# Transformer block: self-attention, cross-attention and gated feed-forward with layer norms

A Trainium2 kernel in raw Bass, and a series of changes to it. Each change is traced through the code, then its result is given.

The kernel runs two sequences per turn of a hardware loop, and the four compute engines walk the same step list `ORDER`, each with its own share of the steps. PE does the matrix products and transposes into PSUM, with the operands of the loop's products split into high and low halves. The scalar engine makes most of the high halves, the exponentials and the gelu; the vector engine makes the low halves, maxima, statistics and residuals; Pool scales the probabilities and normalises rows; the sync engine loads and stores. Weights and context are first staged in `arena`, which later holds queries, keys, values, `probs` and other working tiles. Semaphores that only rise, with waits computed from the turn and the step's index, order all engines.

## The inputs

The reference program's inputs, by name, type and shape:

~~~text
x: float32 [32, 256, 256]
ctx_768: float32 [32, 120, 192]
L0_xattn_wq1: float32 [256, 1024]
L0_xattn_wk1: float32 [256, 1024]
L0_xattn_wv1: float32 [256, 1024]
L0_xattn_wo1: float32 [1024, 256]
L0_xattn_bo1: float32 [256]
L0_xattn_g1: float32 [256]
L0_xattn_b1: float32 [256]
L0_xattn_wq2: float32 [256, 1024]
L0_xattn_wk2: float32 [192, 1024]
L0_xattn_wv2: float32 [192, 1024]
L0_xattn_wo2: float32 [1024, 256]
L0_xattn_bo2: float32 [256]
L0_xattn_g2: float32 [256]
L0_xattn_b2: float32 [256]
L0_xattn_w_ff1: float32 [256, 2048]
L0_xattn_b_ff1: float32 [2048]
L0_xattn_w_ff2: float32 [1024, 256]
L0_xattn_b_ff2: float32 [256]
L0_xattn_g3: float32 [256]
L0_xattn_b3: float32 [256]
~~~

## The kernel

This version passes the check below.

~~~python
from contextlib import ExitStack
import concourse.bass as bass
from concourse import mybir
ALU = mybir.AluOpType
ACT = mybir.ActivationFunctionType
AX = mybir.AxisListType
F32, F16, F32R, I32 = mybir.dt.float32, mybir.dt.float16, mybir.dt.float32r, mybir.dt.int32
P = 128
HEADS, DH = 16, 64
PAIRS = HEADS // 2
EPS = 1e-5
SLOTS = 2
BOUND = 14
Q_SHIFT = 18
C_SHIFT = 22
FLOOR = 2.0 ** -20
EXPONENT = 0x7F800000
WEIGHTS = ["wq1", "wk1", "wv1", "wo1", "wq2", "wk2", "wv2", "wo2", "ff1"]
COL = {n: i for i, n in enumerate(WEIGHTS + ["ctx", "h1", "h2", "h3", "b1", "b2", "b3"])}
NCOL = 16
def make_order():
    A, B = 0, 1
    order = [("stats", A, 1), ("stats", B, 1), ("turn", A, 1)]
    order += [("proj", A, "q1", 0), ("proj", A, "k1", 0), ("scores", 0), ("exp", 0), ("scores", 1), ("exp", 1),
              ("proj", A, "q1", 1), ("proj", A, "k1", 1), ("turn", B, 1)]
    def proj(s, *names):
        return [("proj", s, n[:2], int(n[2])) for n in names]
    def out(s, n):
        return [("out", s, n, 0), ("out", s, n, 1), ("stats", s, n + 1)]
    fills = {
        0: proj(A, "v10", "v12"), 1: proj(A, "q12", "k12"), 2: proj(A, "q13", "k13"), 3: proj(A, "v11", "v13"),
        4: proj(B, "q10", "k10"), 5: proj(B, "q11", "k11"), 6: proj(B, "v10", "v12"), 7: proj(B, "q12", "k12"),
        8: proj(B, "q13", "k13"), 9: out(A, 1), 10: proj(B, "v11", "v13"),
        11: [("ctx", A), ("turn", A, 2)], 12: proj(A, "k20", "q20"), 13: proj(A, "v20", "q21"),
        14: proj(A, "k21", "q22"), 15: proj(A, "v21", "q23"), 16: [("ctx", B)] + proj(B, "k20"),
        17: out(B, 1), 18: proj(B, "v20"), 19: [("turn", B, 2)] + proj(B, "q20"), 20: proj(B, "q21", "v21"),
        21: proj(B, "k21"), 22: proj(B, "q22"), 23: proj(B, "q23"), 25: out(A, 2), 27: [("turn", A, 3)],
    }
    last = 4 * PAIRS - 1
    for p in range(last + 1):
        order.append(("norm", p))
        if p + 2 <= last:
            order.append(("scores", p + 2))
        order += fills.get(p, [])
        order.append(("turn_probs", p))
        if p + 2 <= last:
            order.append(("exp", p + 2))
        order.append(("split_probs", p))
        if p >= 1:
            order.append(("mix", p - 1))
    order.append(("mix", last))
    order += out(B, 2)
    def feed(s):
        steps = []
        for j in range(8 + 2):
            if j < 8:
                steps.append(("ff1", s, j))
            if j >= 2:
                steps.append(("ff2", s, j - 2))
        return steps + [("finish", s)]
    return order + feed(A) + [("turn", B, 3)] + feed(B)
ORDER = make_order()
IN_GROUPS = ("turn", "proj", "ctx", "mix", "out", "ff1")
GROUP = {step: i for i, step in enumerate(x for x in ORDER if x[0] in IN_GROUPS)}
NGROUP = len(GROUP)
HIGH = {step: i for i, step in enumerate(x for x in ORDER if x[0] in ("proj", "mix"))}
NHIGH = len(HIGH)
STATS = {step[1:]: i for i, step in enumerate(x for x in ORDER if x[0] == "stats")}
TURNS = {step[1:]: i for i, step in enumerate(x for x in ORDER if x[0] == "turn")}
CTXS = {step[1]: i for i, step in enumerate(x for x in ORDER if x[0] == "ctx")}
TILES = {step[1:]: i for i, step in enumerate(x for x in ORDER if x[0] == "ff1")}
NPAIR = 4 * PAIRS
NLN = len(STATS)
NTILE = len(TILES)
assert NGROUP % 2 == 0 and NPAIR % 2 == 0 and NTILE % 4 == 0
def of_pair(p):
    return p // PAIRS % 2, p // (2 * PAIRS) + 1, p % PAIRS
def units(p):
    return [2 * p, 2 * p + 1] if p < 2 * PAIRS else [2 * PAIRS + p]
NUNIT = units(NPAIR - 1)[-1] + 1
assert NUNIT % 4 == 0
def bass_xattn_block(nc, x, ctx, w, g, b, bo, b_ff1, out):
    NB, S, D = x.shape
    SK, DC = ctx.shape[1], ctx.shape[2]
    DA = HEADS * DH
    FF = w["ff2"].shape[0]
    KT, TT, AT = D // P, S // P, DA // P
    FT = FF // P
    KC = DC // 2
    TURNS_OF_LOOP = NB // SLOTS
    SCALE = DH ** -0.5
    assert D == 256 and S == 256 and SK <= P and KC <= P and AT == PAIRS and FT == 8
    with ExitStack() as stack:
        def sb(name, shape, dt):
            return stack.enter_context(nc.sbuf_tensor(name, shape, dt))
        def sem(name):
            return stack.enter_context(nc.semaphore(name))
        kp = {n: KC if n in ("wk2", "wv2") else P for n in WEIGHTS}
        shape = {n: [2, AT, D] if n in ("wo1", "wo2") else [2, 2, 2 * FF] if n == "ff1" else [2, 2, DA] for n in WEIGHTS}
        wsb = {n: sb(n, [P] + shape[n], F16) for n in WEIGHTS}
        w2sb = [sb(f"w2_{i}", [P, FT, D], F32R) for i in ("high", "low")]
        ident = sb("ident", [P, P], F32)
        ones = sb("ones", [NCOL, P], F32)
        half = sb("half", [P, TT], F32)
        bias_rows = sb("bias_rows", [P, 3, D], F32)
        NVEC = 3 * 2 * KT + 2 * FT
        vec_rows = sb("vec_rows", [NVEC, P], F32)
        vecs = sb("vecs", [P, NVEC], F32)
        gains = vecs[:, 0:6 * KT].rearrange("p (i c k) -> p i c k", i=3, c=2)
        ffb = vecs[:, 6 * KT:NVEC]
        gains_s = sb("gains_s", [P, 3, 2, KT], F32)
        ffb_a = sb("ffb_a", [P, FT], F32)
        largest = sb("largest", [P, NCOL], F32)
        top = sb("top", [NCOL, 1], F32)
        diag = sb("diag", [NCOL, NCOL], F32)
        bound = sb("bound", [P, NCOL], F32)
        power = sb("power", [P, NCOL], F32)
        up = sb("up", [P, NCOL], F32)
        down = sb("down", [P, NCOL], F32)
        sc = sb("sc", [P, 12], F32)
        score_scale = {1: sc[:, 0:1], 2: sc[:, 1:2]}
        score_minus = {1: sc[:, 2:3], 2: sc[:, 3:4]}
        out_scale = {1: sc[:, 4:5], 2: sc[:, 5:6]}
        ff_scale = sc[:, 6:7]
        ff_up = sc[:, 7:8]
        part = sc[:, 8:12]
        ARENA = 85 * 256
        arena = sb("arena", [P, ARENA], F32)
        taken = [0]
        def carve(words):
            at = taken[0]
            taken[0] += words
            return arena[:, at:at + words]
        qkv = {}
        for s in range(SLOTS):
            qkv[s, "q"] = carve(AT * S).bitcast(F16).rearrange("p (i m n) -> p i m n", i=2, m=AT)
            qkv[s, "k"] = carve(AT * S).bitcast(F16).rearrange("p (i m n) -> p i m n", i=2, m=AT)
            qkv[s, "v"] = carve(TT * DA).bitcast(F16).rearrange("p (i t n) -> p i t n", i=2, t=TT)
        mixed = carve(AT * S).bitcast(F16).rearrange("p (i m n) -> p i m n", i=2, m=AT)
        probs = carve(2 * 2 * TT * S).rearrange("p (r h t k) -> p r h t k", r=2, h=2, t=TT)
        probsT = carve(4 * 512).bitcast(F16).rearrange("p (r i n) -> p r i n", r=4, i=2)
        gelu = carve(2 * S).rearrange("p (r n) -> p r n", r=2)
        gated = carve(2 * S).rearrange("p (r n) -> p r n", r=2)
        h32 = carve(KT * S).rearrange("p (k n) -> p k n", k=KT)
        hT = [carve(KT * S).bitcast(F16).rearrange("p (i k n) -> p i k n", i=2, k=KT) for _ in range(SLOTS)]
        c32 = carve(2 * SK).rearrange("p (k n) -> p k n", k=2)
        cT = [carve(2 * SK).bitcast(F16).rearrange("p (i k n) -> p i k n", i=2, k=2) for _ in range(SLOTS)]
        arena_words = taken[0]
        inner = [sb(f"inner_{i}", [P, 4, S], F32R) for i in ("high", "low")]
        xin = [sb(f"xin{s}", [P, TT, D], F32) for s in range(SLOTS)]
        xres = [sb(f"xres{s}", [P, TT, D], F32) for s in range(SLOTS)]
        xhat = [sb(f"xhat{s}", [P, TT, D], F32) for s in range(SLOTS)]
        stat6 = sb("stat6", [P, TT, 6], F32)
        moments = [sb(f"moments{s}", [P, TT, 2], F32) for s in range(SLOTS)]
        spread = [sb(f"spread{s}", [P, 2, TT], F32) for s in range(SLOTS)]
        cin = [sb(f"cin{s}", [P, DC], F32) for s in range(SLOTS)]
        peak = sb("peak", [P, 2, 4], F32)
        shift = sb("shift", [P, 2, 4], F32)
        total = sb("total", [P, 2, 4], F32)
        share = sb("share", [P, 2, 4], F32)
        score_ps = stack.enter_context(nc.psum_tensor("score_ps", [P, 2, 2, 512], F32))
        probsT_ps = stack.enter_context(nc.psum_tensor("probsT_ps", [P, 2, 512], F32))
        group_ps = stack.enter_context(nc.psum_tensor("group_ps", [P, 2, 512], F32))
        small_in = sem("small_in")
        staged = {n: sem(f"staged_{n}") for n in WEIGHTS + ["ff2", "ctx"]}
        const_ready = sem("const_ready")
        w2_ready = sem("w2_ready")
        setup = sem("setup")
        largest_ready = sem("largest_ready")
        vecs_turned = sem("vecs_turned")
        turned = sem("turned")
        diag_ready = sem("diag_ready")
        spread_out = sem("spread_out")
        scales_ready = sem("scales_ready")
        w_high = sem("w_high")
        w_ready = sem("w_ready")
        pool_past = sem("pool_past")
        dve_past = sem("dve_past")
        x_loaded = [sem(f"x_loaded{s}") for s in range(SLOTS)]
        c_loaded = [sem(f"c_loaded{s}") for s in range(SLOTS)]
        stored = [sem(f"stored{s}") for s in range(SLOTS)]
        stat_step = sem("stat_step")
        stats_ready = sem("stats_ready")
        root_step = sem("root_step")
        xhat_ready = sem("xhat_ready")
        x_biased = [sem(f"x_biased{s}") for s in range(SLOTS)]
        group_full = sem("group_full")
        group_done = sem("group_done")
        group_high = sem("group_high")
        h_high = sem("h_high")
        h_ready = sem("h_ready")
        c_high = sem("c_high")
        c_ready = sem("c_ready")
        scores_full = sem("scores_full")
        peak_ready = sem("peak_ready")
        shift_ready = sem("shift_ready")
        exp_done = sem("exp_done")
        share_ready = sem("share_ready")
        probs_ready = sem("probs_ready")
        probsT_full = sem("probsT_full")
        probsT_high = sem("probsT_high")
        probsT_ready = sem("probsT_ready")
        gelu_done = sem("gelu_done")
        gated_ready = sem("gated_ready")
        inner_high = sem("inner_high")
        inner_ready = sem("inner_ready")
        ff2_full = sem("ff2_full")
        result_ready = sem("result_ready")
        SMALL = 10
        x_view = x.rearrange("n (t p) d -> n p t d", p=P)
        out_view = out.rearrange("n (t p) d -> n p t d", p=P)
        stage, at = {}, 0
        for n in ["ff2", "wq1", "wk1", "wv1", "wo1", "wq2", "wk2", "wv2", "ff1"]:
            words = 16 * FF // 4 if n == "ff1" else 8 * DA // 4
            stage[n] = arena[:, at:at + words]
            at += words
        stage["wo2"] = stage["ff2"]
        assert max(at + 4 * DC, arena_words) <= ARENA
        view = {n: w[n].rearrange("(k p) n -> p k n", p=kp.get(n, P)) for n in WEIGHTS + ["ff2"]}
        LOADS = ["ff2", "wq1", "wk1", "wv1", "wo1", "wq2", "wk2", "wv2", "ff1", "wo2"]
        ctx_all = arena[:, at:at + 4 * DC].rearrange("p (n d) -> p n d", n=4)
        CCH = NB // 4
        ctx_max = sb("ctx_max", [P, CCH], F32)
        ctx_seen = sem("ctx_seen")
        def st(n):
            return stage[n].rearrange("p (k n) -> p k n", k=view[n].shape[1])
        def weight(n, i, k, a, z):
            return wsb[n][0:kp[n], i, k, a:z]
        THREE = ((0, 0), (0, 1), (1, 0))
        def proj_place(kind, s, j, bank, i):
            if kind in ("q1", "k1", "q2"):
                return qkv[s, kind[0]][:, i, 2 * j:2 * j + 2, :], bank.rearrange("p (m n) -> p m n", m=2), Q_SHIFT
            if kind == "v1":
                return qkv[s, "v"][:, i, j // 2, j % 2 * 512:j % 2 * 512 + 512], bank, Q_SHIFT
            if kind == "k2":
                return (qkv[s, "k"][:, i, 4 * j:4 * j + 4, 0:SK],
                        bank[:, 0:4 * SK].rearrange("p (m n) -> p m n", m=4), C_SHIFT)
            return qkv[s, "v"][0:SK, i, 0, j * 512:j * 512 + 512], bank[0:SK], C_SHIFT
        block = stack.enter_context(nc.Block())
        @block.sync
        def _(sp):
            for i in range(3):
                for c, v in enumerate((g[i], b[i])):
                    at = (2 * i + c) * KT
                    sp.dma_start(vec_rows[at:at + KT, :], v.rearrange("(k p) -> k p", p=P)).then_inc(small_in, 16)
                sp.dma_start(bias_rows[:, i, :], bo[i].partition_broadcast(P)).then_inc(small_in, 16)
            sp.dma_start(vec_rows[6 * KT:NVEC, :], b_ff1.rearrange("(m p) -> m p", p=P)).then_inc(small_in, 16)
            def load(turn):
                for s in range(SLOTS):
                    sp.dma_start(xin[s][:], x_view[turn * SLOTS + s]).then_inc(x_loaded[s], 16)
                    sp.dma_start(cin[s][0:SK, :], ctx[turn * SLOTS + s]).then_inc(c_loaded[s], 16)
            load(0)
            for s in range(SLOTS):
                sp.sem_inc(stored[s], 16)
            for n in LOADS:
                if n == "wo2":
                    sp.wait_ge(w2_ready, 2)
                sp.dma_start(st(n)[0:kp.get(n, P)], view[n]).then_inc(staged[n], 16)
                if n == "ff2":
                    for c in range(CCH):
                        if c:
                            sp.wait_ge(ctx_seen, c)
                        sp.dma_start(ctx_all[0:SK], ctx[4 * c:4 * c + 4].rearrange("n s d -> s n d")).then_inc(staged["ctx"], 16)
            def store(turn):
                for s in range(SLOTS):
                    sp.wait_ge(result_ready, turn * SLOTS + s + 1 + SLOTS)
                    sp.dma_start(out_view[turn * SLOTS + s], xres[s][:]).then_inc(stored[s], 16)
            with sp.Fori(0, TURNS_OF_LOOP - 1) as turn:
                for s in range(SLOTS):
                    sp.wait_ge(x_biased[s], turn * 3 + 1)
                    sp.dma_start(xin[s][:], x_view[turn * SLOTS + SLOTS + s]).then_inc(x_loaded[s], 16)
                for s in range(SLOTS):
                    sp.wait_ge(group_full, turn * NGROUP + GROUP["ctx", s] + 1)
                    sp.dma_start(cin[s][0:SK, :], ctx[turn * SLOTS + SLOTS + s]).then_inc(c_loaded[s], 16)
                store(turn)
            store(TURNS_OF_LOOP - 1)
            for s in range(SLOTS):
                sp.wait_ge(stored[s], 16 * TURNS_OF_LOOP + 16)
        @block.gpsimd
        def _(pool):
            nc.gpsimd.memset(ones[:], 1.0).then_inc(const_ready, 1)
            nc.gpsimd.memset(half[:], -0.5).then_inc(const_ready, 1)
            nc.gpsimd.memset(largest[:], 0.0).then_inc(const_ready, 1)
            nc.gpsimd.memset(ident[:], 0.0).then_inc(const_ready, 1)
            pool.wait_ge(const_ready, 4)
            nc.gpsimd.affine_select(out=ident[:], in_=ident[:], compare_op=ALU.not_equal, fill=1.0, base=0,
                                    pattern=[[-1, P]], channel_multiplier=1).then_inc(const_ready, 1)
            pool.wait_ge(const_ready, 5)
            pool.wait_ge(small_in, 16 * SMALL)
            def norm_rows(turn, s, n):
                i = STATS[s, n]
                pool.wait_ge(stats_ready, turn * NLN + i + 1 + 1)
                pool.sem_inc(pool_past, 1)
                nc.gpsimd.tensor_scalar(spread[s][:, 0, :], moments[s][:, :, 1], EPS, None, ALU.add).then_inc(root_step, 1)
                pool.wait_ge(root_step, turn * (2 * NLN) + 2 * i + 1)
                nc.gpsimd.tensor_tensor(spread[s][:, 1, :], spread[s][:, 0, :], half[:], ALU.pow).then_inc(root_step, 1)
                pool.wait_ge(root_step, turn * (2 * NLN) + 2 * i + 2)
                pool.sem_inc(pool_past, 1)
                rows = xin[s] if n == 1 else xres[s]
                for t in range(TT):
                    nc.gpsimd.tensor_scalar(xhat[s][:, t, :], rows[:, t, :], moments[s][:, t, 0:1], spread[s][:, 1, t:t + 1],
                                            ALU.subtract, ALU.mult).then_inc(xhat_ready, 1)
                pool.wait_ge(xhat_ready, turn * (TT * NLN) + TT * (i + 1))
                if n == 1:
                    pool.wait_ge(stored[s], turn * 16 + 16)
                ins = nc.gpsimd.tensor_tensor(xres[s][:], rows[:], bias_rows[:, n - 1:n, :].to_broadcast([P, TT, D]), ALU.add)
                ins.then_inc(x_biased[s], 1)
            def normalise(turn, p):
                _, a, _ = of_pair(p)
                K = S if a == 1 else SK
                pool.wait_ge(share_ready, turn * NPAIR + p + 1)
                pool.sem_inc(pool_past, 1)
                for h in range(2):
                    for t in range(TT):
                        rows = probs[:, p % 2, h, t, 0:K]
                        nc.gpsimd.tensor_scalar(rows, rows, share[:, p % 2, 2 * h + t:2 * h + t + 1], 2.0 ** BOUND,
                                                ALU.mult, ALU.mult).then_inc(probs_ready, 1)
            with pool.Fori(0, TURNS_OF_LOOP) as turn:
                for step in ORDER:
                    if step[0] == "stats":
                        norm_rows(turn, *step[1:])
                    elif step[0] == "norm":
                        normalise(turn, step[1])
        @block.scalar
        def _(act):
            act.wait_ge(scales_ready, 1)
            for n in WEIGHTS:
                act.wait_ge(staged[n], 16)
                nc.scalar.activation(wsb[n][0:kp[n], 0], st(n)[0:kp[n]], ACT.Copy, scale=up[0:kp[n], COL[n]:COL[n] + 1]).then_inc(w_high, 1)
            def group(turn, step):
                act.wait_ge(group_full, turn * NGROUP + GROUP[step] + 1)
                return group_ps[:, GROUP[step] % 2, :]
            def h_halves(turn, s, n):
                act.wait_ge(group_done, turn * NGROUP + GROUP["turn", s, n] + 1 + 2)
                nc.scalar.activation(hT[s][:, 0], h32[:], ACT.Copy).then_inc(h_high, 1)
            def c_halves(turn, s):
                act.wait_ge(group_done, turn * NGROUP + GROUP["ctx", s] + 1 + 2)
                nc.scalar.activation(cT[s][0:KC, 0], c32[0:KC], ACT.Copy).then_inc(c_high, 1)
            def proj(turn, step):
                _, s, kind, j = step
                bank = group(turn, step)
                dst, src, shift_bits = proj_place(kind, s, j, bank, 0)
                nc.scalar.activation(dst, src, ACT.Copy, scale=2.0 ** -shift_bits).then_inc(group_high, 1)
            def exponentials(turn, p):
                _, a, _ = of_pair(p)
                K = S if a == 1 else SK
                act.wait_ge(shift_ready, turn * NPAIR + p + 1)
                if p >= 2:
                    act.wait_ge(probsT_full, turn * NUNIT + units(p - 2)[-1] + 1)
                for h in range(2):
                    for t in range(TT):
                        i = 2 * h + t
                        ins = nc.scalar.activation(probs[:, p % 2, h, t, 0:K], score_ps[:, p % 2, h, t * K:t * K + K], ACT.Exp,
                                                   scale=score_scale[a], bias=shift[:, p % 2, i:i + 1],
                                                   accum_out=total[:, p % 2, i:i + 1])
                ins.then_inc(exp_done, 1)
            def probs_high(turn, p):
                K = S if p < 2 * PAIRS else SK
                R = P if p < 2 * PAIRS else SK
                for u in units(p):
                    act.wait_ge(probsT_full, turn * NUNIT + u + 1)
                    nc.scalar.activation(probsT[0:R, u % 4, 0, :], probsT_ps[0:R, u % 2, :], ACT.Copy).then_inc(probsT_high, 1)
            def mix(turn, step):
                _, _, j = of_pair(step[1])
                bank = group(turn, step)
                nc.scalar.activation(mixed[:, 0, j, :], bank[:, 0:S], ACT.Copy, scale=2.0 ** -BOUND).then_inc(group_high, 1)
            def gate(turn, step):
                _, s, j = step
                bank = group(turn, step)
                nc.scalar.activation(gelu[:, j % 2, :], bank[:, S:2 * S], ACT.Gelu, scale=ff_scale,
                                     bias=ffb[:, FT + j:FT + j + 1]).then_inc(gelu_done, 1)
            with act.Fori(0, TURNS_OF_LOOP) as turn:
                for step in ORDER:
                    if step[0] == "turn":
                        h_halves(turn, *step[1:])
                    elif step[0] == "ctx":
                        c_halves(turn, step[1])
                    elif step[0] == "proj":
                        proj(turn, step)
                    elif step[0] == "exp":
                        exponentials(turn, step[1])
                    elif step[0] == "split_probs":
                        probs_high(turn, step[1])
                    elif step[0] == "mix":
                        mix(turn, step)
                    elif step[0] == "ff1":
                        gate(turn, step)
        @block.vector
        def _(dve):
            count = [0]
            def link(ins):
                count[0] += 1
                ins.then_inc(setup, 1)
                dve.wait_ge(setup, count[0])
            dve.wait_ge(staged["ff2"], 16)
            nc.vector.tensor_copy(w2sb[0][:], st("ff2")).then_inc(w2_ready, 1)
            dve.wait_ge(w2_ready, 1)
            nc.vector.tensor_tensor(w2sb[1][:], st("ff2"), w2sb[0][:].bitcast(F32), ALU.subtract).then_inc(w2_ready, 1)
            dve.wait_ge(w2_ready, 2)
            dve.wait_ge(const_ready, 5)
            for c in range(CCH):
                dve.wait_ge(staged["ctx"], 16 * (c + 1))
                nc.vector.tensor_reduce(ctx_max[0:SK, c:c + 1], ctx_all[0:SK], AX.XY, ALU.max, apply_absolute_value=True).then_inc(ctx_seen, 1)
            dve.wait_ge(ctx_seen, CCH)
            link(nc.vector.tensor_reduce(largest[0:SK, COL["ctx"]:COL["ctx"] + 1], ctx_max[0:SK], AX.X, ALU.max))
            dve.wait_ge(vecs_turned, 1)
            link(nc.vector.tensor_copy(vecs[:], group_ps[:, 1, 0:NVEC]))
            for i in range(3):
                for c, n in enumerate(("h", "b")):
                    k = COL[f"{n}{i + 1}"]
                    link(nc.vector.tensor_reduce(largest[:, k:k + 1], gains[:, i, c, :], AX.X, ALU.max, apply_absolute_value=True))
            for n in WEIGHTS:
                dve.wait_ge(staged[n], 16)
                link(nc.vector.tensor_reduce(largest[0:kp[n], COL[n]:COL[n] + 1], st(n)[0:kp[n]], AX.XY, ALU.max, apply_absolute_value=True))
            dve.sem_inc(largest_ready, 1)
            dve.wait_ge(turned, 1)
            link(nc.vector.tensor_reduce(top[:], group_ps[0:NCOL, 0, 0:P], AX.X, ALU.max))
            nc.vector.tensor_scalar(diag[:], ident[0:NCOL, 0:NCOL], top[:, 0:1], None, ALU.mult).then_inc(diag_ready, 1)
            dve.wait_ge(spread_out, 1)
            link(nc.vector.tensor_copy(bound[:], group_ps[:, 1, 0:NCOL]))
            h, hb = COL["h1"], COL["b1"]
            link(nc.vector.tensor_tensor(bound[:, h:h + 3], bound[:, h:h + 3], bound[:, hb:hb + 3], ALU.add))
            link(nc.vector.tensor_scalar(bound[:, h:h + 3], bound[:, h:h + 3], float(D) ** 0.5, None, ALU.mult))
            link(nc.vector.tensor_scalar(bound[:], bound[:], FLOOR, None, ALU.max))
            link(nc.vector.tensor_scalar(power[:].bitcast(I32), bound[:].bitcast(I32), EXPONENT, None, ALU.bitwise_and))
            link(nc.vector.reciprocal(up[:], power[:]))
            link(nc.vector.tensor_scalar(up[:], up[:], 2.0 ** (BOUND - 1), None, ALU.mult))
            link(nc.vector.tensor_scalar(down[:], power[:], 2.0 ** (1 - BOUND), None, ALU.mult))
            def times(dst, one, two, factor):
                link(nc.vector.scalar_tensor_tensor(dst, one, factor, two, ALU.mult, ALU.mult))
            def d(n):
                return down[:, COL[n]:COL[n] + 1]
            def u(n):
                return up[:, COL[n]:COL[n] + 1]
            times(part[:, 0:1], d("h1"), d("wq1"), 2.0 ** Q_SHIFT)
            times(part[:, 1:2], d("h1"), d("wk1"), 2.0 ** Q_SHIFT)
            times(score_scale[1], part[:, 0:1], part[:, 1:2], SCALE)
            times(part[:, 2:3], d("h2"), d("wq2"), 2.0 ** Q_SHIFT)
            times(part[:, 3:4], d("ctx"), d("wk2"), 2.0 ** C_SHIFT)
            times(score_scale[2], part[:, 2:3], part[:, 3:4], SCALE)
            for a in (1, 2):
                link(nc.vector.tensor_scalar(score_minus[a], score_scale[a], -1.0, None, ALU.mult))
            times(part[:, 0:1], d("h1"), d("wv1"), 2.0 ** Q_SHIFT)
            times(out_scale[1], part[:, 0:1], d("wo1"), 1.0)
            times(part[:, 1:2], d("ctx"), d("wv2"), 2.0 ** C_SHIFT)
            times(out_scale[2], part[:, 1:2], d("wo2"), 1.0)
            times(ff_scale, d("h3"), d("ff1"), 1.0)
            times(ff_up, u("h3"), u("ff1"), 1.0)
            link(nc.vector.tensor_scalar(ffb_a[:], ffb[:, 0:FT], ff_up, None, ALU.mult))
            for i in range(3):
                link(nc.vector.tensor_scalar(gains_s[:, i], gains[:, i], u(f"h{i + 1}"), None, ALU.mult))
            dve.sem_inc(scales_ready, 1)
            for i, n in enumerate(WEIGHTS):
                dve.wait_ge(w_high, i + 1)
                nc.vector.scalar_tensor_tensor(wsb[n][0:kp[n], 1], st(n)[0:kp[n]], up[0:kp[n], COL[n]:COL[n] + 1], wsb[n][0:kp[n], 0],
                                               ALU.mult, ALU.subtract).then_inc(w_ready, 1)
            dve.sem_inc(group_done, 2)
            dve.sem_inc(probsT_ready, 2)
            dve.sem_inc(result_ready, SLOTS)
            dve.sem_inc(stats_ready, 1)
            def group(turn, step):
                dve.wait_ge(group_full, turn * NGROUP + GROUP[step] + 1)
                return group_ps[:, GROUP[step] % 2, :]
            def stats(turn, s, n):
                i = STATS[s, n]
                if n == 1:
                    dve.wait_ge(x_loaded[s], turn * 16 + 16)
                else:
                    dve.wait_ge(group_done, turn * NGROUP + GROUP["out", s, n - 1, TT - 1] + 1 + 2)
                rows = xin[s] if n == 1 else xres[s]
                dve.wait_ge(stats_ready, turn * NLN + i + 1)
                for t in range(TT):
                    ins = nc.vector.bn_stats(stat6[:, t, :], rows[:, t, :])
                ins.then_inc(stat_step, 1)
                dve.wait_ge(stat_step, turn * NLN + i + 1)
                dve.sem_inc(dve_past, 1)
                for t in range(TT):
                    ins = nc.vector.bn_aggr(moments[s][:, t, :], stat6[:, t, :])
                ins.then_inc(stats_ready, 1)
            def h_halves(turn, step):
                _, s, n = step
                i = TURNS[s, n]
                bank = group(turn, step)
                for k in range(KT):
                    ins = nc.vector.tensor_scalar(h32[:, k, :], bank[:, k * S:k * S + S], gains_s[:, n - 1, 0, k:k + 1],
                                                  gains_s[:, n - 1, 1, k:k + 1], ALU.mult, ALU.add)
                ins.then_inc(group_done, 1)
                dve.wait_ge(h_high, turn * NLN + i + 1)
                nc.vector.tensor_tensor(hT[s][:, 1], h32[:], hT[s][:, 0], ALU.subtract).then_inc(h_ready, 1)
            def c_halves(turn, step):
                _, s = step
                bank = group(turn, step)
                nc.vector.tensor_scalar(c32[0:KC], bank[0:KC, 0:2 * SK].rearrange("p (k n) -> p k n", k=2), u("ctx")[0:KC], None,
                                        ALU.mult).then_inc(group_done, 1)
                dve.wait_ge(c_high, turn * SLOTS + CTXS[s] + 1)
                nc.vector.tensor_tensor(cT[s][0:KC, 1], c32[0:KC], cT[s][0:KC, 0], ALU.subtract).then_inc(c_ready, 1)
            def low(turn, step, dst, src, high, factor):
                dve.wait_ge(group_high, turn * NHIGH + HIGH[step] + 1)
                nc.vector.scalar_tensor_tensor(dst, src, factor, high, ALU.mult, ALU.subtract).then_inc(group_done, 1)
            def proj(turn, step):
                _, s, kind, j = step
                bank = group_ps[:, GROUP[step] % 2, :]
                high, src, shift_bits = proj_place(kind, s, j, bank, 0)
                dst, _, _ = proj_place(kind, s, j, bank, 1)
                low(turn, step, dst, src, high, 2.0 ** -shift_bits)
            def mix(turn, step):
                _, _, j = of_pair(step[1])
                low(turn, step, mixed[:, 1, j, :], group_ps[:, GROUP[step] % 2, 0:S], mixed[:, 0, j, :], 2.0 ** -BOUND)
            def maxima(turn, p):
                _, a, _ = of_pair(p)
                K = S if a == 1 else SK
                dve.wait_ge(scores_full, turn * NPAIR + p + 1)
                nc.vector.tensor_reduce(peak[:, p % 2, :].rearrange("p (h t) -> p h t", h=2),
                                        score_ps[:, p % 2, :, 0:TT * K].rearrange("p h (t k) -> p h t k", t=TT),
                                        AX.X, ALU.max).then_inc(peak_ready, 1)
                dve.wait_ge(peak_ready, turn * NPAIR + p + 1)
                nc.vector.tensor_scalar(shift[:, p % 2, :], peak[:, p % 2, :], score_minus[a], None, ALU.mult).then_inc(shift_ready, 1)
            def shares(turn, p):
                dve.wait_ge(exp_done, turn * NPAIR + p + 1)
                nc.vector.reciprocal(share[:, p % 2, :], total[:, p % 2, :]).then_inc(share_ready, 1)
            def probs_low(turn, p):
                R = P if p < 2 * PAIRS else SK
                for unit in units(p):
                    dve.wait_ge(probsT_high, turn * NUNIT + unit + 1)
                    nc.vector.tensor_tensor(probsT[0:R, unit % 4, 1, :], probsT_ps[0:R, unit % 2, :], probsT[0:R, unit % 4, 0, :],
                                            ALU.subtract).then_inc(probsT_ready, 1)
            def residual(turn, step):
                _, s, n, t = step
                bank = group(turn, step)
                dve.wait_ge(x_biased[s], turn * 3 + n)
                nc.vector.scalar_tensor_tensor(xres[s][:, t, :], bank[:, 0:D], out_scale[n], xres[s][:, t, :],
                                               ALU.mult, ALU.add).then_inc(group_done, 1)
            def inner_halves(turn, step):
                _, s, j = step
                i = TILES[s, j]
                dve.wait_ge(gelu_done, turn * NTILE + i + 1)
                bank = group_ps[:, GROUP[step] % 2, :]
                nc.vector.scalar_tensor_tensor(gated[:, j % 2, :], bank[:, 0:S], ffb_a[:, j:j + 1], gelu[:, j % 2, :],
                                               ALU.add, ALU.mult).then_inc(group_done, 1)
                dve.wait_ge(group_done, turn * NGROUP + GROUP[step] + 1 + 2)
                nc.vector.tensor_copy(inner[0][:, j % 4, :], gated[:, j % 2, :]).then_inc(inner_high, 1)
                dve.wait_ge(inner_high, turn * NTILE + i + 1)
                nc.vector.tensor_tensor(inner[1][:, j % 4, :], gated[:, j % 2, :], inner[0][:, j % 4, :].bitcast(F32),
                                        ALU.subtract).then_inc(inner_ready, 1)
            def finish(turn, s):
                dve.wait_ge(ff2_full, turn * SLOTS + s + 1)
                dve.wait_ge(x_biased[s], turn * 3 + 3)
                ins = nc.vector.scalar_tensor_tensor(xres[s][:], score_ps[:, s, :, 0:D], ff_scale, xres[s][:], ALU.mult, ALU.add)
                ins.then_inc(result_ready, 1)
            with dve.Fori(0, TURNS_OF_LOOP) as turn:
                for step in ORDER:
                    if step[0] == "stats":
                        stats(turn, *step[1:])
                    elif step[0] == "turn":
                        h_halves(turn, step)
                    elif step[0] == "ctx":
                        c_halves(turn, step)
                    elif step[0] == "proj":
                        proj(turn, step)
                    elif step[0] == "scores":
                        maxima(turn, step[1])
                    elif step[0] == "norm":
                        shares(turn, step[1])
                    elif step[0] == "split_probs":
                        probs_low(turn, step[1])
                    elif step[0] == "mix":
                        mix(turn, step)
                    elif step[0] == "out":
                        residual(turn, step)
                    elif step[0] == "ff1":
                        inner_halves(turn, step)
                    elif step[0] == "finish":
                        finish(turn, step[1])
        @block.tensor
        def _(pe):
            pe.wait_ge(const_ready, 5)
            pe.wait_ge(small_in, 16 * SMALL)
            nc.tensor.transpose(group_ps[:, 1, 0:NVEC], vec_rows[:], ident[0:NVEC, 0:NVEC]).then_inc(vecs_turned, 1)
            pe.wait_ge(largest_ready, 1)
            nc.tensor.transpose(group_ps[0:NCOL, 0, 0:P], largest[:], ident[:]).then_inc(turned, 1)
            pe.wait_ge(diag_ready, 1)
            nc.tensor.matmul(group_ps[:, 1, 0:NCOL], ones[:], diag[:], start=True, stop=True).then_inc(spread_out, 1)
            pe.wait_ge(w_ready, len(WEIGHTS))
            def group(turn, step):
                pe.wait_ge(group_done, turn * NGROUP + GROUP[step] + 1)
                return group_ps[:, GROUP[step] % 2, :]
            def done(turn, step):
                pe.wait_ge(group_done, turn * NGROUP + GROUP[step] + 1 + 2)
            def turn_rows(turn, step):
                _, s, n = step
                pe.wait_ge(xhat_ready, turn * (TT * NLN) + TT * (STATS[s, n] + 1))
                bank = group(turn, step)
                for k in range(KT):
                    for t in range(TT):
                        ins = nc.tensor.transpose(bank[:, k * S + t * P:k * S + t * P + P], xhat[s][:, t, k * P:k * P + P], ident[:])
                ins.then_inc(group_full, 1)
            def turn_ctx(turn, step):
                _, s = step
                pe.wait_ge(c_loaded[s], turn * 16 + 16)
                bank = group(turn, step)
                for k in range(2):
                    ins = nc.tensor.transpose(bank[0:KC, k * SK:k * SK + SK], cin[s][0:SK, k * KC:k * KC + KC], ident[0:SK, 0:SK])
                ins.then_inc(group_full, 1)
            def proj(turn, step):
                _, s, kind, j = step
                if kind[1] == "1":
                    pe.wait_ge(h_ready, turn * NLN + TURNS[s, 1] + 1)
                elif kind == "q2":
                    pe.wait_ge(h_ready, turn * NLN + TURNS[s, 2] + 1)
                else:
                    pe.wait_ge(c_ready, turn * SLOTS + CTXS[s] + 1)
                bank = group(turn, step)
                name = "w" + kind
                if kind in ("q1", "k1", "q2", "k2"):
                    src = cT[s][0:KC] if kind == "k2" else hT[s]
                    n, per = (SK, 4) if kind == "k2" else (S, 2)
                    for m in range(per):
                        mt = per * j + m
                        for k in range(2):
                            for i, (a, z) in enumerate(THREE):
                                ins = nc.tensor.matmul(bank[:, m * n:m * n + n], weight(name, z, k, mt * P, mt * P + P), src[:, a, k, :],
                                                       start=(k == 0 and i == 0), stop=(k == 1 and i == 2))
                else:
                    t, c = (j // 2, j % 2) if kind == "v1" else (0, j)
                    M = P if kind == "v1" else SK
                    src = hT[s] if kind == "v1" else cT[s][0:KC]
                    for k in range(2):
                        for i, (a, z) in enumerate(THREE):
                            ins = nc.tensor.matmul(bank[0:M], src[:, a, k, t * P:t * P + M], weight(name, z, k, c * 512, c * 512 + 512),
                                                   start=(k == 0 and i == 0), stop=(k == 1 and i == 2))
                ins.then_inc(group_full, 1)
            def scores(turn, p):
                s, a, j = of_pair(p)
                done(turn, ("proj", s, f"q{a}", j // 2))
                done(turn, ("proj", s, f"k{a}", j // 2 if a == 1 else j // 4))
                if p < 2:
                    pe.wait_ge(result_ready, turn * SLOTS + p + 1)
                else:
                    pe.wait_ge(exp_done, turn * NPAIR + p - 1)
                K = S if a == 1 else SK
                q, k = qkv[s, "q"], qkv[s, "k"]
                for t in range(TT):
                    for i, (a_, z) in enumerate(THREE):
                        for h in range(2):
                            r = slice(h * DH, h * DH + DH)
                            ins = nc.tensor.matmul(score_ps[:, p % 2, h, t * K:t * K + K], q[r, a_, j, t * P:t * P + P], k[r, z, j, 0:K],
                                                   start=(i == 0), stop=(i == 2))
                ins.then_inc(scores_full, 1)
            def turn_probs(turn, p):
                _, a, _ = of_pair(p)
                pe.wait_ge(probs_ready, turn * (4 * NPAIR) + 4 * (p + 1))
                for h in range(2):
                    u = units(p)[h if a == 1 else 0]
                    if a == 1 or h == 0:
                        pe.wait_ge(probsT_ready, turn * NUNIT + u + 1)
                    for k in range(TT if a == 1 else 1):
                        K = P if a == 1 else SK
                        for t in range(TT):
                            at = (k if a == 1 else h) * S + t * P
                            ins = nc.tensor.transpose(probsT_ps[0:K, u % 2, at:at + P], probs[:, p % 2, h, t, k * P:k * P + K], ident[:])
                    if a == 1 or h == 1:
                        ins.then_inc(probsT_full, 1)
            def mix(turn, step):
                p = step[1]
                s, a, j = of_pair(p)
                if a == 1:
                    done(turn, ("proj", s, "v1", 2 + j // 4))
                else:
                    done(turn, ("proj", s, "v2", j // 4))
                pe.wait_ge(probsT_ready, turn * NUNIT + units(p)[-1] + 1 + 2)
                bank = group(turn, step)
                v = qkv[s, "v"]
                kts = TT if a == 1 else 1
                K = P if a == 1 else SK
                for k in range(kts):
                    for i, (a_, z) in enumerate(THREE):
                        for h in range(2):
                            u = units(p)[h if a == 1 else 0]
                            at = (k if a == 1 else h) * S
                            ins = nc.tensor.matmul(bank[h * DH:h * DH + DH, 0:S], v[0:K, z, k, (2 * j + h) * DH:(2 * j + h + 1) * DH],
                                                   probsT[0:K, u % 4, a_, at:at + S], start=(k == 0 and i == 0), stop=(k == kts - 1 and i == 2))
                ins.then_inc(group_full, 1)
            def project_out(turn, step):
                _, s, n, t = step
                last = (n - 1) * 2 * PAIRS + s * PAIRS + PAIRS - 1
                done(turn, ("mix", last))
                bank = group(turn, step)
                for c in range(AT):
                    for i, (a, z) in enumerate(THREE):
                        ins = nc.tensor.matmul(bank[:, 0:D], mixed[:, a, c, t * P:t * P + P], wsb[f"wo{n}"][:, z, c, :],
                                               start=(c == 0 and i == 0), stop=(c == AT - 1 and i == 2))
                ins.then_inc(group_full, 1)
            def ff1(turn, step):
                _, s, j = step
                pe.wait_ge(h_ready, turn * NLN + TURNS[s, 3] + 1)
                bank = group(turn, step)
                for half_ in (1, 0):
                    at = half_ * FF + j * P
                    for k in range(KT):
                        for i, (a, z) in enumerate(THREE):
                            ins = nc.tensor.matmul(bank[:, half_ * S:half_ * S + S], weight("ff1", z, k, at, at + P), hT[s][:, a, k, :],
                                                   start=(k == 0 and i == 0), stop=(k == KT - 1 and i == 2))
                ins.then_inc(group_full, 1)
            def ff2(turn, step):
                _, s, j = step
                if j == 0:
                    pe.wait_ge(exp_done, turn * NPAIR + NPAIR - 1 + s)
                pe.wait_ge(inner_ready, turn * NTILE + TILES[s, j] + 1)
                for t in range(TT):
                    for i, (a, z) in enumerate(THREE):
                        ins = nc.tensor.matmul(score_ps[:, s, t, 0:D], inner[a][:, j % 4, t * P:t * P + P], w2sb[z][:, j, :],
                                               start=(j == 0 and i == 0), stop=(j == FT - 1 and i == 2))
                if j == FT - 1:
                    ins.then_inc(ff2_full, 1)
            with pe.Fori(0, TURNS_OF_LOOP) as turn:
                for step in ORDER:
                    if step[0] == "turn":
                        turn_rows(turn, step)
                    elif step[0] == "ctx":
                        turn_ctx(turn, step)
                    elif step[0] == "proj":
                        proj(turn, step)
                    elif step[0] == "scores":
                        scores(turn, step[1])
                    elif step[0] == "turn_probs":
                        turn_probs(turn, step[1])
                    elif step[0] == "mix":
                        mix(turn, step)
                    elif step[0] == "out":
                        project_out(turn, step)
                    elif step[0] == "ff1":
                        ff1(turn, step)
                    elif step[0] == "ff2":
                        ff2(turn, step)
def kernel(**inputs):
    import numpy as np
    import concourse.bacc as bacc
    from concourse.bass_utils import run_bass_kernel_spmd
    nc = bacc.Bacc("TRN2", target_bir_lowering=False, num_devices=1, dynamic_dma_scratch_size=2048)
    arrays, aps = {}, {}
    for name, value in inputs.items():
        array = np.ascontiguousarray(value)
        arrays[f"in_{name}"] = array
        aps[name] = nc.dram_tensor(f"in_{name}", array.shape, mybir.dt.from_np(array.dtype), kind="ExternalInput").ap()
    shape = inputs["x"].shape
    out = nc.dram_tensor("out", shape, F32, kind="ExternalOutput").ap()
    def of(name):
        return aps["L0_xattn_" + name]
    w = {n: of(n) for n in WEIGHTS if n != "ff1"}
    w["ff1"], w["ff2"] = of("w_ff1"), of("w_ff2")
    bass_xattn_block(nc, aps["x"], aps["ctx_768"], w, [of(f"g{i}") for i in (1, 2, 3)], [of(f"b{i}") for i in (1, 2, 3)],
                     [of("bo1"), of("bo2"), of("b_ff2")], of("b_ff1"), out)
    result = run_bass_kernel_spmd(nc, [arrays], core_ids=[0])
    return result.results[0]["out"]
~~~

## The check

Each version is built for the chip and then run in the instruction-level simulator with its race detector on. The run must end, and the outputs must be finite and agree with the reference within bounds. A version can fail by a data race (a PSUM bank conflict among them), a semaphore race, a deadlock, NaN or inf, wrong values, a read of memory that it has not written, or a refusal by the build. The simulator fills memory that was never written with NaN and refuses most reads of bytes that still belong to an earlier tile.

## Change 1, to the kernel above

~~~diff
--- before.py
+++ after.py
@@ -250,8 +250,6 @@
                     sp.dma_start(xin[s][:], x_view[turn * SLOTS + s]).then_inc(x_loaded[s], 16)
                     sp.dma_start(cin[s][0:SK, :], ctx[turn * SLOTS + s]).then_inc(c_loaded[s], 16)
             load(0)
-            for s in range(SLOTS):
-                sp.sem_inc(stored[s], 16)
             for n in LOADS:
                 if n == "wo2":
                     sp.wait_ge(w2_ready, 2)
@@ -275,7 +273,7 @@
                 store(turn)
             store(TURNS_OF_LOOP - 1)
             for s in range(SLOTS):
-                sp.wait_ge(stored[s], 16 * TURNS_OF_LOOP + 16)
+                sp.wait_ge(stored[s], 16 * TURNS_OF_LOOP)
         @block.gpsimd
         def _(pool):
             nc.gpsimd.memset(ones[:], 1.0).then_inc(const_ready, 1)
@@ -289,7 +287,7 @@
             pool.wait_ge(small_in, 16 * SMALL)
             def norm_rows(turn, s, n):
                 i = STATS[s, n]
-                pool.wait_ge(stats_ready, turn * NLN + i + 1 + 1)
+                pool.wait_ge(stats_ready, turn * NLN + i + 1)
                 pool.sem_inc(pool_past, 1)
                 nc.gpsimd.tensor_scalar(spread[s][:, 0, :], moments[s][:, :, 1], EPS, None, ALU.add).then_inc(root_step, 1)
                 pool.wait_ge(root_step, turn * (2 * NLN) + 2 * i + 1)
@@ -302,7 +300,7 @@
                                             ALU.subtract, ALU.mult).then_inc(xhat_ready, 1)
                 pool.wait_ge(xhat_ready, turn * (TT * NLN) + TT * (i + 1))
                 if n == 1:
-                    pool.wait_ge(stored[s], turn * 16 + 16)
+                    pool.wait_ge(stored[s], turn * 16)
                 ins = nc.gpsimd.tensor_tensor(xres[s][:], rows[:], bias_rows[:, n - 1:n, :].to_broadcast([P, TT, D]), ALU.add)
                 ins.then_inc(x_biased[s], 1)
             def normalise(turn, p):
@@ -457,7 +455,6 @@
             dve.sem_inc(group_done, 2)
             dve.sem_inc(probsT_ready, 2)
             dve.sem_inc(result_ready, SLOTS)
-            dve.sem_inc(stats_ready, 1)
             def group(turn, step):
                 dve.wait_ge(group_full, turn * NGROUP + GROUP[step] + 1)
                 return group_ps[:, GROUP[step] % 2, :]
@@ -468,7 +465,7 @@
                 else:
                     dve.wait_ge(group_done, turn * NGROUP + GROUP["out", s, n - 1, TT - 1] + 1 + 2)
                 rows = xin[s] if n == 1 else xres[s]
-                dve.wait_ge(stats_ready, turn * NLN + i + 1)
+                dve.wait_ge(stats_ready, turn * NLN + i)
                 for t in range(TT):
                     ins = nc.vector.bn_stats(stat6[:, t, :], rows[:, t, :])
                 ins.then_inc(stat_step, 1)
~~~

The change drops the start-up increments of `stored` and `stats_ready` and lowers every wait on these two semaphores by the same amount. Two things are to be checked: whether the lowered `stats_ready` waits still order `bn_aggr` before the reads of `moments` and the rewrite of `stat6`, and whether the wait for `turn * 16` on `stored[s]` keeps `xres[s]` intact until the previous turn's store has landed.

`stats` posts `stats_ready` once per step, on its last `bn_aggr`, and a turn has `NLN` = 6 steps. Starting from 0, the count equals the finished steps. `norm_rows` waits for `turn * NLN + i + 1`, which needs step i's own post, so `moments[s]` is written. The Trainium skill's page "PSUM — Partial Sum Buffer" says that VectorE's queue is strict FIFO and that an update attached to an instruction fires at its completion, so the post covers both `bn_aggr`. `stats` waits for `turn * NLN + i`, the post of the step before, so `stat6` has been read when `bn_stats` rewrites it. Step 0 of turn 0 asks for 0, and `stat6` then has no earlier reader.

`store` adds 16 to `stored[s]` once per turn. In turn k `norm_rows` waits for 16k, the stores of turns 0 to k - 1, before writing `xres[s]`; in turn 0 there is no store to wait for. The closing wait counts `TURNS_OF_LOOP - 1` stores in the loop and one after it.

Verdict: it passes the check.

Result: the version passed the check.

## Change 2, to the kernel above

~~~diff
--- before.py
+++ after.py
@@ -37,15 +37,19 @@
         21: proj(B, "k21"), 22: proj(B, "q22"), 23: proj(B, "q23"), 25: out(A, 2), 27: [("turn", A, 3)],
     }
     last = 4 * PAIRS - 1
+    order.append(("norm", 0))
     for p in range(last + 1):
-        order.append(("norm", p))
+        fill = list(fills.get(p, []))
+        if p + 1 <= last:
+            order.append(("norm", p + 1))
         if p + 2 <= last:
             order.append(("scores", p + 2))
-        order += fills.get(p, [])
-        order.append(("turn_probs", p))
-        if p + 2 <= last:
+            order += fill[:1]
             order.append(("exp", p + 2))
-        order.append(("split_probs", p))
+            order += fill[1:]
+        else:
+            order += fill
+        order += [("turn_probs", p), ("split_probs", p)]
         if p >= 1:
             order.append(("mix", p - 1))
     order.append(("mix", last))
@@ -124,7 +128,7 @@
         ff_scale = sc[:, 6:7]
         ff_up = sc[:, 7:8]
         part = sc[:, 8:12]
-        ARENA = 85 * 256
+        ARENA = 93 * 256
         arena = sb("arena", [P, ARENA], F32)
         taken = [0]
         def carve(words):
@@ -137,7 +141,7 @@
             qkv[s, "k"] = carve(AT * S).bitcast(F16).rearrange("p (i m n) -> p i m n", i=2, m=AT)
             qkv[s, "v"] = carve(TT * DA).bitcast(F16).rearrange("p (i t n) -> p i t n", i=2, t=TT)
         mixed = carve(AT * S).bitcast(F16).rearrange("p (i m n) -> p i m n", i=2, m=AT)
-        probs = carve(2 * 2 * TT * S).rearrange("p (r h t k) -> p r h t k", r=2, h=2, t=TT)
+        probs = carve(4 * 2 * TT * S).rearrange("p (r h t k) -> p r h t k", r=4, h=2, t=TT)
         probsT = carve(4 * 512).bitcast(F16).rearrange("p (r i n) -> p r i n", r=4, i=2)
         gelu = carve(2 * S).rearrange("p (r n) -> p r n", r=2)
         gated = carve(2 * S).rearrange("p (r n) -> p r n", r=2)
@@ -312,7 +316,7 @@
                 pool.sem_inc(pool_past, 1)
                 for h in range(2):
                     for t in range(TT):
-                        rows = probs[:, p % 2, h, t, 0:K]
+                        rows = probs[:, p % 4, h, t, 0:K]
                         nc.gpsimd.tensor_scalar(rows, rows, share[:, p % 2, 2 * h + t:2 * h + t + 1], 2.0 ** BOUND,
                                                 ALU.mult, ALU.mult).then_inc(probs_ready, 1)
             with pool.Fori(0, TURNS_OF_LOOP) as turn:
@@ -345,12 +349,10 @@
                 _, a, _ = of_pair(p)
                 K = S if a == 1 else SK
                 act.wait_ge(shift_ready, turn * NPAIR + p + 1)
-                if p >= 2:
-                    act.wait_ge(probsT_full, turn * NUNIT + units(p - 2)[-1] + 1)
                 for h in range(2):
                     for t in range(TT):
                         i = 2 * h + t
-                        ins = nc.scalar.activation(probs[:, p % 2, h, t, 0:K], score_ps[:, p % 2, h, t * K:t * K + K], ACT.Exp,
+                        ins = nc.scalar.activation(probs[:, p % 4, h, t, 0:K], score_ps[:, p % 2, h, t * K:t * K + K], ACT.Exp,
                                                    scale=score_scale[a], bias=shift[:, p % 2, i:i + 1],
                                                    accum_out=total[:, p % 2, i:i + 1])
                 ins.then_inc(exp_done, 1)
@@ -657,7 +659,7 @@
                         K = P if a == 1 else SK
                         for t in range(TT):
                             at = (k if a == 1 else h) * S + t * P
-                            ins = nc.tensor.transpose(probsT_ps[0:K, u % 2, at:at + P], probs[:, p % 2, h, t, k * P:k * P + K], ident[:])
+                            ins = nc.tensor.transpose(probsT_ps[0:K, u % 2, at:at + P], probs[:, p % 4, h, t, k * P:k * P + K], ident[:])
                     if a == 1 or h == 1:
                         ins.then_inc(probsT_full, 1)
             def mix(turn, step):
~~~

The change moves `norm` and `exp` steps earlier in `make_order`, deepens `probs` to four slots, enlarges the arena and drops the `probsT_full` wait in `exponentials`. Two things are to be checked: whether the remaining waits free each `probs`, `share` and `total` slot before it is rewritten, and whether the new order lets every engine's waits be met by steps that other engines can reach.

`exponentials` of pair p + 4 rewrites pair p's `probs` slot in iteration p + 2. In iteration p the scalar engine ran `probs_high(p)`, which waits for `probsT_full` at `units(p)[-1] + 1`; PE posts that in `turn_probs`, after waiting for `probs_ready` at `4 * (p + 1)`. Pool's write and PE's read are over. `shares(p + 2)` rewrites `share[p % 2]` in iteration p + 1, behind `probs_low(p)`, which hangs on the same chain. `total[p % 2]` is rewritten after `shift_ready` from `maxima(p + 2)`, queued on vector behind `shares(p)`. The arena grows by 8 * 256 = 2048 words, the size of two slots.

The four compute engines walk one `ORDER`. `norm` p + 1 needs `exp` p + 1, from iteration p - 1 or the prefix; `scores` p + 2 needs `exp` p; `exp` p + 2 needs `scores` p + 2, just ahead; `turn_probs` p needs `norm` p and an earlier `split_probs`; `mix` p - 1 needs `split_probs` p - 1. `scores`, fills and `mix` keep their relative order. No wait points to a later step, so no circle can close.

Verdict: it passes the check.

Result: the version passed the check.

## Change 3, on top of change 1

~~~diff
--- before.py
+++ after.py
@@ -250,6 +250,8 @@
                     sp.dma_start(xin[s][:], x_view[turn * SLOTS + s]).then_inc(x_loaded[s], 16)
                     sp.dma_start(cin[s][0:SK, :], ctx[turn * SLOTS + s]).then_inc(c_loaded[s], 16)
             load(0)
+            for s in range(SLOTS):
+                sp.sem_inc(stored[s], 16)
             for n in LOADS:
                 if n == "wo2":
                     sp.wait_ge(w2_ready, 2)
~~~

The change restores the 16 increments of each `stored[s]` on the sync engine before the weight loads, with the waits on `stored` left unchanged. Two things are to be checked: whether the wait for `turn * 16` in `norm_rows` implies that the previous turn's store has finished reading `xres[s]`, and whether the closing wait for `16 * TURNS_OF_LOOP` implies that the last store has landed.

`sp.sem_inc(stored[s], 16)` puts each count at 16 before any store is issued, and the store of turn 0 takes `stored[0]` from 16 to 32. In turn 1 `norm_rows` with n == 1 waits for `turn * 16`, which is 16. The start-up amount alone meets it. Pool's other waits lead back to `stats_ready` and `x_loaded[0]`, and the sync engine issues that load before `store(turn)`; neither count is posted by the store. The Trainium skill's page "DMA: Bandwidth & Descriptors" says that only the full increment of 16 shows a transfer complete, and here none of the store's 16 is waited for. The `tensor_tensor` writes `xres[0]` while turn 0's store may still be reading it: a data race.

The closing wait asks for `16 * TURNS_OF_LOOP`, which the start-up 16 and `TURNS_OF_LOOP - 1` stores meet, so the last store need not have landed. This second fault lies at the end of the kernel, after the write in turn 1.

Verdict: it fails with a data race.

Result: the version failed with a data race.

~~~text
RaceCondition: Single-core race (core 0)
WRITE(xres0) without proper synchronization with prior op READ(xres0) that updates stored0 to 32, but this WRITE only waited on stored0 >= 0. The prior op is SDMA packets on HWDGE queue of SP (qSPDynamicHW) engines 0,1,2,3,4,5,6,7,8,9,10,11,12,13,14,15 (#36 on engine 0).
Prior Instruction I-144 :  SP DMACopy out=[dt.float32@out_set:R[SP_tmp_142][[256, 128], [32768, 2], [1, 256]], R64[SP_bcreg1_lo:SP_bcreg1_hi]] in=[dt.float32@xres0_set:[[512, 128], [256, 2], [1, 256]], R64[SP_bcreg1_lo:SP_bcreg1_hi]] queue=qSPDynamicHW mode=Copy oob_is_err=True cce_op=AluOpType.bypass single_packet=False ant_dge_precooked=True  update:S[stored0]+=16
[cut]
~~~

## Change 4, on top of change 1

~~~diff
--- before.py
+++ after.py
@@ -298,7 +298,6 @@
                 for t in range(TT):
                     nc.gpsimd.tensor_scalar(xhat[s][:, t, :], rows[:, t, :], moments[s][:, t, 0:1], spread[s][:, 1, t:t + 1],
                                             ALU.subtract, ALU.mult).then_inc(xhat_ready, 1)
-                pool.wait_ge(xhat_ready, turn * (TT * NLN) + TT * (i + 1))
                 if n == 1:
                     pool.wait_ge(stored[s], turn * 16)
                 ins = nc.gpsimd.tensor_tensor(xres[s][:], rows[:], bias_rows[:, n - 1:n, :].to_broadcast([P, TT, D]), ALU.add)
@@ -465,7 +464,6 @@
                 else:
                     dve.wait_ge(group_done, turn * NGROUP + GROUP["out", s, n - 1, TT - 1] + 1 + 2)
                 rows = xin[s] if n == 1 else xres[s]
-                dve.wait_ge(stats_ready, turn * NLN + i)
                 for t in range(TT):
                     ins = nc.vector.bn_stats(stat6[:, t, :], rows[:, t, :])
                 ins.then_inc(stat_step, 1)
~~~

The change removes the `xhat_ready` wait before the bias addition in `norm_rows` and the `stats_ready` wait before `bn_stats` in `stats`. Two things are to be checked: whether the `xhat` instructions have finished reading `rows` before `xres[s]` is rewritten or `x_biased[s]` releases `xin[s]`, and whether each `bn_aggr` has finished reading `stat6` before the next `bn_stats` writes it.

For n == 1 `rows` is `xin[s]`, which the `xhat` instructions and the bias addition only read, and the post on `x_biased[s]` follows them on Pool's FIFO. For n of 2 and 3 `rows` is `xres[s]`, so the addition rewrites what the `xhat` instructions read, and no wait stands between them any more. The first such step is `("stats", A, 2)`, in fill 9.

`stat6` is one buffer for all steps, and `ORDER` opens with `("stats", A, 1)` and `("stats", B, 1)`. Step 0 waits for `stat_step` at 1, which covers its `bn_stats`; its two `bn_aggr` then read `stat6`, and vector never waits for their `stats_ready` post. Step 1 waits only for `x_loaded[1]` before `bn_stats` writes `stat6[:, 0, :]`. The Trainium skill's page "VectorE: DVE Perf Modes" calls the DRAIN between operations a start-to-start gap, not a data-visibility fence. The write is unordered with the read by the first `bn_aggr`: a data race in the second step, long before fill 9.

Verdict: it fails with a data race.

Result: the version failed with a data race.

~~~text
RaceCondition: Single-core race (core 0)
WRITE(stat6) without proper synchronization with prior op READ(stat6) which is DVE instruction #67, but this WRITE is only synchronized with DVE instructions through #66.
Prior Instruction I-1557 : DVE BNStatsAggregate out=[dt.float32@moments0_set:[[4, 128], [1, 2]]] in=[dt.float32@stat6_set:[[12, 128], [1, 6]]] 
Current Instruction I-1560 : DVE BNStats wait:S[x_loaded1]>=R[DVE_tmp_1546] out=[dt.float32@stat6_set:[[12, 128], [1, 6]]] in=[dt.float32@xin1_set:[[512, 128], [1, 256]]] 
~~~

## Change 5, to the kernel above

~~~diff
--- before.py
+++ after.py
@@ -457,7 +457,6 @@
             dve.sem_inc(group_done, 2)
             dve.sem_inc(probsT_ready, 2)
             dve.sem_inc(result_ready, SLOTS)
-            dve.sem_inc(stats_ready, 1)
             def group(turn, step):
                 dve.wait_ge(group_full, turn * NGROUP + GROUP[step] + 1)
                 return group_ps[:, GROUP[step] % 2, :]
~~~

The change removes the increment of `stats_ready` on the vector engine before its loop and leaves every wait on that semaphore as it was. Two things are to be checked: whether `stats_ready` can reach the value that `stats` waits for before the `bn_aggr` of that same step runs, and whether it can reach the value that `norm_rows` waits for at each step.

`stats_ready` now starts at 0, and the only line that raises it is `ins.then_inc(stats_ready, 1)` on the last `bn_aggr` of a step. The first step, `("stats", A, 1)`, has i = 0 in turn 0. Once `x_loaded[0]` is 16, `dve.wait_ge(stats_ready, turn * NLN + i + 1)` asks for 1. The `bn_aggr` that would make it 1 is queued behind this wait, after `bn_stats` and the `stat_step` wait. The vector engine waits for itself, and the count stays at 0.

`norm_rows` asks for `turn * NLN + i + 1 + 1`, which is 2, so Pool stops and posts neither `xhat_ready` nor `x_biased`. PE stops in `turn_rows`, which needs `xhat_ready` at 2; the scalar engine stops in `h_halves`, which needs `group_done` at 3 with 2 posted; sync stops for `x_biased[0]` at 1. Every chain ends at vector's own wait. Pool's wait is a second fault: the last step of the last turn asks for one more than all posts together. The first step already deadlocks.

Verdict: it deadlocks.

Result: the version deadlocked.

~~~text
DeadlockException: Deadlock detected!
simulate(): machine quiescent with 8 timeline(s) still parked — deadlock:
  Core 0: DVE waits for an instruction of its own.
  The program has branches, so an instruction said to be still to come may never run.
  Core 0: DVE is stuck at I-1564 (BNStats, kernel.py:472): stats_ready (Sem132) is 0 and must be >= 1. DVE I-1569 (BNStatsAggregate, kernel.py:477) would add 1, but comes 4 instructions after this wait, on the same engine; 5 more instructions would add to it.
  Core 0: PE is stuck at I-5475 (FusedRegOps, just before kernel.py:594): xhat_ready (Sem134) is 0 and must be >= 2. PL I-197 (TensorScalarPtr, kernel.py:301) would add 1, but comes 7 instructions after I-185, where PL is stuck; 11 more instructions would add to it.
[cut]
~~~

## Change 6, to the kernel above

~~~diff
--- before.py
+++ after.py
@@ -468,7 +468,7 @@
                 else:
                     dve.wait_ge(group_done, turn * NGROUP + GROUP["out", s, n - 1, TT - 1] + 1 + 2)
                 rows = xin[s] if n == 1 else xres[s]
-                dve.wait_ge(stats_ready, turn * NLN + i + 1)
+                dve.wait_ge(stats_ready, turn * NLN + i)
                 for t in range(TT):
                     ins = nc.vector.bn_stats(stat6[:, t, :], rows[:, t, :])
                 ins.then_inc(stat_step, 1)
~~~

The change lowers by one the `stats_ready` value that `stats` waits for before `bn_stats`, while the start-up increment and the wait in `norm_rows` stay. Two things are to be checked: whether the previous `bn_aggr` has finished reading `stat6` before `bn_stats` rewrites it, and whether the `stats_ready` wait in `norm_rows` still implies that `moments[s]` is written.

`dve.sem_inc(stats_ready, 1)` leaves the count at 1 before the loop, and each step's last `bn_aggr` adds 1. Step i waits for `turn * NLN + i`, in turn 0 for 0 at `("stats", A, 1)` and for 1 at `("stats", B, 1)`. That 1 is the start-up post, so step 1 waits for no `bn_aggr` at all. Both steps use the single `stat6`. Step 0's `stat_step` wait covers its `bn_stats` only; its two `bn_aggr` read `stat6` afterwards. Step 1 then passes `x_loaded[1]` and the `stats_ready` wait, and its `bn_stats` writes `stat6[:, 0, :]`. Being behind the `bn_aggr` on the same queue orders the issue and does not wait for the completion. No semaphore says that the `bn_aggr` with t = 0 has read those values, so the write races with the read.

`norm_rows` waits for `turn * NLN + i + 1 + 1`. Less the start-up post, that is `turn * NLN + i + 1` posts by `bn_aggr`, step i's included. `moments[s]` is written when Pool reads it; this place holds, and the race stands at `stat6`.

Verdict: it fails with a data race.

Result: the version failed with a data race.

~~~text
RaceCondition: Single-core race (core 0)
WRITE(stat6) without proper synchronization with prior op READ(stat6) which is DVE instruction #67, but this WRITE is only synchronized with DVE instructions through #66.
Prior Instruction I-1569 : DVE BNStatsAggregate out=[dt.float32@moments0_set:[[4, 128], [1, 2]]] in=[dt.float32@stat6_set:[[12, 128], [1, 6]]] 
Current Instruction I-1573 : DVE BNStats wait:S[stats_ready]>=R[DVE_tmp_1565] out=[dt.float32@stat6_set:[[12, 128], [1, 6]]] in=[dt.float32@xin1_set:[[512, 128], [1, 256]]] 
~~~

## Change 7, on top of change 2

~~~diff
--- before.py
+++ after.py
@@ -316,7 +316,7 @@
                 pool.sem_inc(pool_past, 1)
                 for h in range(2):
                     for t in range(TT):
-                        rows = probs[:, p % 4, h, t, 0:K]
+                        rows = probs[:, p % 2, h, t, 0:K]
                         nc.gpsimd.tensor_scalar(rows, rows, share[:, p % 2, 2 * h + t:2 * h + t + 1], 2.0 ** BOUND,
                                                 ALU.mult, ALU.mult).then_inc(probs_ready, 1)
             with pool.Fori(0, TURNS_OF_LOOP) as turn:
~~~

The change makes `normalise` index `probs` by `p % 2`, while `exponentials` and `turn_probs` keep indexing it by `p % 4`. Two things are to be checked: whether the rows that `normalise` scales are those that `exponentials` wrote and `turn_probs` reads for the same pair, and whether no other engine accesses the slot that `normalise` rewrites during that write.

`exponentials` writes pair p to `probs[:, p % 4]` and `turn_probs` reads that index, while `normalise` scales `probs[:, p % 2]`. The two agree only where p % 4 is 0 or 1. Pair 2 lies in slot 2, but `normalise(2)` scales slot 0, so `turn_probs(2)` reads rows without their share and the factor `2.0 ** BOUND`. Two pairs of every four are wrong, which shows only when outputs are compared at the end.

Slot 0, which `normalise(2)` writes, is also the slot of pair 4. `norm` 2 stands in iteration 1, and `exp` 4 in iteration 2, ahead of `turn_probs` 2. `normalise(2)` takes `probs_ready` to 12, a value first waited for by `turn_probs(2)`. Up to `exp` 4 the scalar engine has waited for `probsT_full` from `turn_probs(1)`, which stands for `probs_ready` at 8, and for `shift_ready` at 5, which comes from PE and vector. Neither includes `normalise(2)`. Pool's write and the `ACT.Exp` write of slot 0 are unordered: a data race in turn 0, before any comparison.

Verdict: it fails with a data race.

Result: the version failed with a data race.

~~~text
RaceCondition: Single-core race (core 0)
WRITE(arena) without proper synchronization with prior op WRITE(arena) which is Pool instruction #30, but this WRITE is only synchronized with Pool instructions through #29.
Prior Instruction I-246 :  PL TensorScalarPtr out=[dt.float32@arena_set+14336:[[23808, 128], [1, 256]]] in=[dt.float32@arena_set+14336:[[23808, 128], [1, 256]], dt.float32@share_set:[[8, 128], [1, 1]], 16384] op0=AluOpType.mult reverse0=False op1=AluOpType.mult reverse1=False apply_transpose=False is_tensor_scalar_addr=False is_scalar_tensor_tensor=False is_tensor_tensor_scan=False negate_second_output=False  update:S[probs_ready]++1
[cut]
~~~
